# A change to a kernel

A Trainium2 kernel in raw Bass. Each change is traced through the code before it is run; then its result is given, and at the end why.

## The inputs

The reference program's inputs, by name, type and shape:

~~~text
L0_attn_x: float32 [1, 2048, 256]
L0_attn_W_qkv: float32 [256, 768]
L0_attn_W_o: float32 [256, 256]
L0_ffn_w_gate_up: float32 [2048, 256]
L0_ffn_w_proj: float32 [256, 1024]
L1_attn_Wq: float32 [256, 256]
L1_attn_bq: float32 [256]
L1_attn_Wk: float32 [256, 256]
L1_attn_bk: float32 [256]
L1_attn_Wv: float32 [256, 256]
L1_attn_bv: float32 [256]
L1_attn_Wo: float32 [256, 256]
L1_attn_bo: float32 [256]
L1_ffn_w_gate: float32 [256, 1024]
L1_ffn_w_up: float32 [256, 1024]
L1_ffn_w_down: float32 [1024, 256]
~~~

## The kernel

This version passes the check below. Parts that the changes do not touch are left out, as marked.

~~~python
from collections import namedtuple
from contextlib import ExitStack
import numpy as np
import concourse.bass as bass
from concourse import mybir
F32 = mybir.dt.float32
F32R = mybir.dt.float32r
BF16 = mybir.dt.bfloat16
ALU = mybir.AluOpType
ACT = mybir.ActivationFunctionType
AX = mybir.AxisListType
P = 128
TOK = 2048
D = 256
NT = TOK // P
BLK = 512
NB = TOK // BLK
TPB = BLK // P
KD = D // P
HEADS = 16
HD = D // HEADS
HID = 4 * D
NCH = HID // P
GCH = 4
GROUP = 64
HG = 4
NG = HEADS // HG
VW = 32
NPAIR = HEADS // 2
HALF = P // 2
Q_PARTS = (0, 0, 1)
K_PARTS = (0, 1, 0)
SECS = len(Q_PARTS)
XROW = 2 * HD
MROWS = 3
# ... lines 36 to 38 left out
def ds(a, n):
    return bass.ds(a, n)
def named(g, nc, prefix, names):
    sems = [nc.alloc_semaphore(name=f"{prefix}_{n}") for n in names.split()]
    g.sems += sems
    return namedtuple("Semaphores", names)(*sems)
class Shared:
    pass
def recycle(nc, g):
    nc.all_engine_barrier()
    nc.clear_and_free_semaphores(g.sems)
    nc.all_engine_barrier()
    g.sems = []
# ... lines 52 to 56 left out
def is_first(b):
    return isinstance(b, int) and b == 0
# ... lines 59 to 109 stand in the diff
        ones = ctx.enter_context(nc.sbuf_tensor("set_ones", [P, P], BF16))
        sc = ctx.enter_context(nc.sbuf_tensor("set_scale", [P, NW], BF16))
        SL = 4
# ... lines 113 to 127 stand in the diff
            e.wait_ge(s.xin, 80)
        @block.gpsimd
        def _(e):
            e.memset(g.mhalf[:, :], -0.5)
            e.memset(g.one_col[:, :], 1.0).then_inc(s.misc, 1)
            e.wait_ge(s.misc, 1)
            for c in range(n):
                cs = slice(c * C, (c + 1) * C)
                e.wait_ge(s.wh, c + 1)
# ... lines 137 to 142 stand in the diff
            for c in range(n):
                part = 2 * HID // C
                if c % part == 0:
                    e.wait_ge([s.w0, s.w1, s.w2][c // part], 16)
# ... lines 147 to 152 stand in the diff
            for c in range(n):
                e.wait_ge(s.ab, c + 1)
                if c >= 4:
# ... lines 156 to 161 stand in the diff
            e.tensor_copy(g.identb[:, :], g.ident[:, :])
            e.tensor_copy(ones[:, :], g.cst[:, P + BLK:2 * P + BLK]).then_inc(s.cst, 1)
            for c in range(n):
                cs = slice(c * C, (c + 1) * C)
                h = c % SL
                e.wait_ge(s.sums, c + 1)
                e.tensor_scalar(sc[:, cs], g.ps[:, c % 4, :], 1.0 / GROUP, 1e-8, ALU.mult, ALU.max).then_inc(s.sc, 1)
                if c >= SL:
                    e.wait_ge(s.done, c - SL + 1)
                e.tensor_scalar(what[:, h, :], wb[:, cs], 0.0, 2.0, ALU.is_gt, ALU.mult).then_inc(s.neg, 1)
                e.wait_ge(s.sc, c + 1)
                e.scalar_tensor_tensor(out=mag[:, h, :], in0=sc[:, cs], scalar=257.0 / 512.0, in1=ab[:, cs],
                                       op0=ALU.mult, op1=ALU.is_lt).then_inc(s.big, 1)
                e.wait_ge(s.big, c + 1)
                e.tensor_tensor(mag[:, h, :], mag[:, h, :], sc[:, cs], ALU.mult).then_inc(s.mag, 1)
                e.wait_ge(s.mag, c + 1)
# ... lines 178 to 227 stand in the diff
        if ternary:
            sq = sb("sq", [P, 2, BLK], F32)
            ssq = sb("ssq", [P, 2, BLK], F32)
# ... lines 231 to 235 left out
        else:
            ab = sb("abs", [P, 2, GCH, BLK], F32)
            win = sb("win", [P, 6, BLK], BF16)
            rank = sb("rank", [P, GCH, BLK], BF16)
            w_up = [t[:, :].rearrange("p (k h) -> p k h", k=KD) for t in (g.wgu_h, g.wgu_l)]
            w_dn = [t[:, :].rearrange("p (c d) -> p c d", c=NCH) for t in (g.wdn_h, g.wdn_l)]
            terms = [(0, 0), (0, 1), (1, 0)]
# ... lines 243 to 248 stand in the diff
            def gate_up(b, c):
                n = b * NCH + c
                if not (is_first(b) and c < 3) and c != 1:
                    e.wait_ge(s.mul, n - 1 if c in (0, NCH - 1) else n - 2)
                if ternary and c == 4 and not is_first(b):
                    e.wait_ge(s.ms, b)
# ... lines 255 to 262 stand in the diff
                ins.then_inc(s.gu, 1)
            def down(b, u, tiles=range(TPB)):
                e.wait_ge(s.hlo, b * NCH + u * GCH + GCH)
                if u == 0 and not is_first(b):
                    e.wait_ge(s.res, b)
                for j in tiles:
                    todo = [(i, w, x) for i in range(GCH) for w, x in terms]
                    for q, (i, w, x) in enumerate(todo):
                        ins = e.matmul(g.ps[:, 6 + j // 2, (j % 2) * D:(j % 2 + 1) * D], hp[x][:, u, i, j * P:(j + 1) * P],
                                       w_dn[w][:, u * GCH + i, :], start=u == 0 and q == 0 and j % 2 == 0,
                                       stop=u == 1 and q == len(todo) - 1, skip_group_check=True)
                if j == TPB - 1:
                    ins.then_inc(s.dn if u else s.dnh, 1)
            def squares(b, last):
                e.wait_ge(s.sqc, b * NCH + NCH)
                e.wait_ge(s.mul, last)
                for j in range(TPB):
                    for u in range(2):
# ... lines 281 to 291 stand in the diff
                    if ternary:
                        if c == 2 and not is_first(b):
# ... lines 294 to 297 left out
                    elif not is_first(b):
                        if c == 4:
                            down(b - 1, 0)
                        if c == NCH - 2 and not is_last(b):
# ... lines 302 to 312 stand in the diff
            down(NB - 1, 1)
        @block.scalar
        def _(e):
            def silu(b, c):
                n = b * NCH + c
                e.wait_ge(s.gu, n + 1)
                if not (is_first(b) and c < 2):
                    e.wait_ge(s.mul, n - 1)
                e.activation(sil[:, c % 2, :], g.ps[:, slots[c], :], ACT.Silu).then_inc(s.silu, 1)
            def hi(b, c):
# ... lines 323 to 327 left out
            def side(b, c):
                n = b * NCH + c
                e.wait_ge(s.mul, n + 1)
                if ternary:
# ... lines 332 to 334 left out
                    e.activation(sq[:, c % 2, :], h32[:, c // GCH, c % GCH, :], ACT.Square).then_inc(s.sq, 1)
                else:
                    if not is_first(b):
                        e.wait_ge(s.hlo, n - NCH + 1)
# ... lines 339 to 345 stand in the diff
                    if c:
# ... lines 347 to 359 stand in the diff
                for i in range(NCH):
                    hi(NB - 1, i)
        @block.vector
        def _(e):
            def multiply(b, c):
                n = b * NCH + c
                e.wait_ge(s.silu, n + 1)
                if not is_first(b):
                    e.wait_ge(s.sq if ternary else s.keep, n - NCH + 1)
                e.tensor_tensor(h32[:, c // GCH, c % GCH, :], sil[:, c % 2, :], g.ps[:, slots[c] + 1, :],
                                ALU.mult).then_inc(s.mul, 1)
            def lo(b, c):
# ... lines 372 to 374 left out
            PAIRS = [(0, 1), (0, 2), (0, 3), (1, 2), (1, 3), (2, 3)]
            def choose(b, u, i):
# ... lines 377 to 379 left out
                if i < 2:
                    for q in range(3 * i, 3 * i + 3):
                        ins = e.tensor_tensor(win[:, q, :], ab[:, u, PAIRS[q][0], :], ab[:, u, PAIRS[q][1], :], ALU.is_ge)
# ... lines 383 to 399 left out
            def mean_squares(b):
                e.wait_ge(s.sqs, b + 1)
                e.tensor_scalar(ms[:, :], g.ps[:, TB, 0:TPB], 4.0 / HID, 4.0 * RMS_EPS, ALU.mult, ALU.add).then_inc(s.ms, 1)
            def residual(b):
# ... lines 404 to 406 left out
                for j in range(TPB):
                    xt = g.x[:, ds(b * TPB + j, 1), :].rearrange("p a d -> p (a d)")
                    ins = e.scalar_tensor_tensor(out=xt, in0=g.ps[:, 6 + j // 2, (j % 2) * D:(j % 2 + 1) * D],
                                                 scalar=inv[:, j:j + 1] if ternary else 0.5, in1=xt, op0=ALU.mult, op1=ALU.add)
# ... lines 411 to 417 stand in the diff
                        if c:
                            lo(b, c - 1)
                        elif not is_first(b):
                            lo(b - 1, NCH - 1)
                        if c == 2 and not is_first(b):
                            mean_squares(b - 1)
                        if c == 6 and not is_first(b):
                            residual(b - 1)
                    elif c >= GCH:
# ... lines 427 to 440 stand in the diff
                mean_squares(NB - 1)
            else:
                for i in range(GCH):
# ... lines 444 to 447 left out
            e.wait_ge(s.res, NB)
        @block.gpsimd
        def _(e):
            def lo(b, c):
                e.wait_ge(s.hhi, b * NCH + c + 1)
                e.tensor_tensor(hl[:, c // GCH, c % GCH, :], hs[:, c // GCH, c % GCH, :],
                                hh[:, c // GCH, c % GCH, :].bitcast(F32), ALU.subtract).then_inc(s.hlo, 1)
            def sum_squares(b, u):
                for i in range(1, GCH):
                    n = b * NCH + u * GCH + i
                    e.wait_ge(s.sq, n + 1)
                    if i == 1:
                        if u == 0 and not is_first(b):
                            e.wait_ge(s.sqs, b)
                        e.tensor_tensor(ssq[:, u, :], sq[:, 0, :], sq[:, 1, :], ALU.add).then_inc(s.sqc, 2)
# ... lines 463 to 468 stand in the diff
            def body(b):
# ... lines 470 to 486 stand in the diff
            else:
                for i in range(NCH):
                    lo(NB - 1, i)
        if out is not None:
            @block.sync
            def _(e):
                for b in range(NB):
                    e.wait_ge(s.res, b + 1)
                    e.dma_start(out.rearrange("(t p) d -> p t d", p=P)[:, b * TPB:(b + 1) * TPB, :],
                                g.x[:, b * TPB:(b + 1) * TPB, :]).then_inc(s.out, 16)
                e.wait_ge(s.out, 16 * NB)
        else:
            @block.sync
            def _(e):
                fetch(e, s.next, ahead)
                e.wait_ge(s.next, 16 * len(ahead))
Projections = namedtuple("Projections", "tensor scalar vector gpsimd sync load_k queries_stored parts_stored keys_loaded "
                         "pairs_read values_read")
def projections(nc, g, name, rope, a, sb, splits, small):
# ... lines 506 to 513 stand in the diff
    C = 1024
    splits = [(splits[0], wqkv_h, wqkv_l), (splits[1], g.wo_h, g.wo_l)]
    pieces = [(i, c, min(C, raw.shape[1] - c)) for i, (raw, _, _) in enumerate(splits) for c in range(0, raw.shape[1], C)]
    first_pieces = sum(1 for i, _, _ in pieces if i == 0)
# ... lines 518 to 520 left out
    if rope:
        brow_raw = spare[0:HALF // 2 + 1, 6, :]
# ... lines 523 to 529 stand in the diff
    tab = [s.tab0, s.tab1] if rope else []
    def section(sec):
# ... lines 532 to 537 left out
            return own[:, q, :, :]
        return own[:, q, :, :] if q < NS - 4 else spare[:, 2 * (q - NS + 4):2 * (q - NS + 5), :].bitcast(F32R)
# ... lines 540 to 548 stand in the diff
                    e.wait_ge(s.za, 2 * (b * NM + m - 1))
                if not rope and not is_first(b):
                    e.wait_ge(s.r1, (b - 1) * NM + m + 1)
                for swapped in range(2 if rope else 1):
# ... lines 553 to 575 stand in the diff
                if j % 2:
# ... lines 577 to 583 stand in the diff
        for b in range(NB):
            body(b)
    def scalar(e):
        def body(b):
            for m in range(NM):
# ... lines 589 to 591 left out
                    e.wait_ge(s.qk, b * NM + m + 1)
                if b * NM + m >= NS:
# ... lines 594 to 600 stand in the diff
                             g.ps[:, 6 + v, :].rearrange("p (j h d) -> p j h d", j=2, d=HD), ACT.Copy).then_inc(s.vev, 1)
# ... lines 602 to 608 stand in the diff
    def vector(e, first_maxima):
        def rotate(b, m):
# ... lines 611 to 623 left out
        def remainder(b, m):
            e.wait_ge(s.p0, b * NM + m + 1)
            e.tensor_tensor(parts(b, m)[:, 1, :], z[:, m % 2, :] if rope else g.ps[:, 2 + m, :],
                            parts(b, m)[:, 0, :].bitcast(F32), ALU.subtract).then_inc(s.r1, 1)
        def body(b):
            for m in range(NM):
# ... lines 630 to 660 stand in the diff
            e.tensor_scalar(g.brow[:, :], one.broadcast_to([HALF // 2 + 1, 2 * D]), 0.0, None, ALU.mult).then_inc(s.brow, 1)
            e.wait_ge(s.sm, 16 * len(small))
# ... lines 663 to 666 left out
            e.tensor_tensor(g.brow[low, :], brow_raw[low, :], g.brow[low, :].bitcast(F32), ALU.subtract).then_inc(s.brow, 1)
            e.wait_ge(s.wlo, len(pieces))
        for b in range(NB):
            body(b)
    def gpsimd(e):
        e.memset(g.v[:, :, :, HD:HD + 1], 1.0).then_inc(s.vinit, 1)
        def body(b):
            if not is_last(b):
                pool_rstd(e, g, s, b + 1)
# ... lines 676 to 682 stand in the diff
        for c in range(NM // 2, NM):
            e.wait_ge(cp[slot(b, c)], stored(b, c))
        for sec in range(SECS):
            src = a["qk_scratch"][K_PARTS[sec], 1, :, ds(b * BLK, BLK)].rearrange("(h r d) t -> r d h t", r=2, d=HD)
            for r in range(2):
                row = r * HALF + section(sec)
                e.dma_start(g.kt[row:row + HD, :, ds(b * BLK, BLK)].bitcast(F32), src[r]).then_inc(kl[b], 16)
    def sync(e, first_queries):
# ... lines 691 to 693 left out
        for dst, src in small:
# ... lines 695 to 701 left out
        for b in range(NB):
# ... lines 703 to 708 left out
            for m in range(NM):
                e.wait_ge(s.r1, b * NM + m + 1)
                dst = a["qk_scratch"][:, m // 2, m % 2 * P:(m % 2 + 1) * P, b * BLK:(b + 1) * BLK]
# ... lines 712 to 739 left out
def attention_phase(nc, g, name, rope, a, qx, splits, small):
    names = "ql qnext qrest amm mx cfin cm cp ct ctc cdma st ex pv ose ot ri"
    with ExitStack() as ctx:
        s = named(g, nc, name, names)
        def sb(n, shape, dt, c=ctx):
            return c.enter_context(nc.sbuf_tensor(f"{name}_{n}", shape, dt))
# ... lines 746 to 759 left out
        SB, OB = 3, 7
        QLOAD = (2 * SECS + 2) * 16
        STEPS = [(qb, hg) for qb in range(NB) for hg in range(NG)]
# ... lines 763 to 765 left out
        for qb, _ in STEPS:
# ... lines 767 to 805 left out
        def ahead(i):
            return range(sum(AHEAD[:i]), sum(AHEAD[:i + 1]))
        block = ctx.enter_context(nc.Block())
        @block.tensor
        def _(e):
# ... lines 811 to 931 left out
        def _(e):
            ring = 0
            read = 0
            def maxima(k, bank=None):
                nonlocal ring, read
                st, qb, p, t, c, w = max_item(k)
                if bank is None:
                    bank = slot_bank(ring)
# ... lines 940 to 989 left out
        def _(e):
            kv.gpsimd(e)
            cr = crow[:, :, :].rearrange("p t (r a h) -> p a h r t", r=2, a=MROWS)
            whole, rest = [t[:, :, :].rearrange("p (h r) t -> p h r t", r=2) for t in (cneg, crem)]
            for st in range(NS):
                e.wait_ge(s.cm, st + 1)
                if st:
                    e.wait_ge(s.ct, st)
                e.tensor_copy(cr[:, 0], whole).then_inc(s.cp, 1)
                e.wait_ge(s.cp, 3 * st + 1)
                e.tensor_tensor(rest, whole, cr[:, 0], ALU.subtract).then_inc(s.cp, 1)
                e.wait_ge(s.cp, 3 * st + 2)
                e.tensor_copy(cr[:, 1], rest).then_inc(s.cp, 1)
                e.wait_ge(s.cp, 3 * st + 3)
                e.tensor_tensor(cr[:, 2], rest, cr[:, 1], ALU.subtract).then_inc(s.cfin, 1)
        @block.scalar
        def _(e):
# ... lines 1007 to 1047 left out
        def _(e):
            def load_q(qb, hg, n, loaded):
                pairs, toks = slice(hg // 2, (hg + n) // 2), slice(qb * BLK, (qb + 1) * BLK)
                for sec in range(SECS):
                    src = a["qk_scratch"][Q_PARTS[sec], 0, hg * HD:(hg + n) * HD, toks].rearrange("(h r d) t -> r d h t", r=2, d=HD)
# ... lines 1053 to 1088 left out
                    load_q(qb + 1, hg * HG, HG, s.ql)
            e.wait_ge(s.cdma, 32 * NS)
# ... lines 1091 to 1096 stand in the diff
        wo = [t[:, :].rearrange("p (k n) -> p k n", k=KD) for t in (g.wo_h, g.wo_l)]
        yp = [yh, yl]
        C = 1024
        splits = [(loads[0][2], g.wgu_h, g.wgu_l), (loads[1][2], g.wdn_h, g.wdn_l)] if loads else []
        cuts = [(i, slice(c, c + C)) for i, (raw, _, _) in enumerate(splits) for c in range(0, raw.shape[1], C)]
        block = ctx.enter_context(nc.Block())
        @block.tensor
        def _(e):
            yv = g.y[:, :, :].rearrange("p (b a t) c -> p b a t c", b=NB, a=NG)
            def transposes(b):
                if b >= 2:
                    e.wait_ge(s.xlo, (b - 1) * KD)
                for a in range(NG):
                    k, r = a // (NG // KD), a % (NG // KD) * HG * HD
                    for j in range(TPB):
                        ins = e.matmul(g.ps[r:r + HG * HD, 2 * (b % 2) + k, j * P:(j + 1) * P], yv[:, b, a, j, :],
                                       g.ident[:, :], start=True, stop=True)
                ins.then_inc(s.tr, 1)
            def project(b):
                e.wait_ge(s.xlo, b * KD + KD)
                for j in range(TPB):
                    if b:
                        e.wait_ge(s.res, (b - 1) * TPB + j + 1)
                    todo = [(k, w, x) for k in range(KD) for w, x in [(0, 0), (0, 1), (1, 0)]]
                    for q, (k, w, x) in enumerate(todo):
                        ins = e.matmul(g.ps[:, 4 + j, 0:D], yp[x][:, b % 2, k, j * P:(j + 1) * P], wo[w][:, k, :],
                                       start=q == 0, stop=not bias and q == len(todo) - 1)
                    if bias:
                        ins = e.matmul(g.ps[:, 4 + j, 0:D], g.one_row[:, :], g.brow[:, D:2 * D], start=False, stop=True)
                    ins.then_inc(s.o, 1)
            transposes(0)
            for b in range(NB):
# ... lines 1129 to 1134 stand in the diff
                e.wait_ge(s.tr, b + 1)
                if b >= 2:
                    e.wait_ge(s.o, (b - 1) * TPB)
                for k in range(KD):
                    e.activation(yh[:, b % 2, k, :], g.ps[:, 2 * (b % 2) + k, :], ACT.Copy).then_inc(s.xhi, 1)
                if loads and b >= 2:
                    e.wait_ge((s.w0, s.w1)[b - 2], 16)
                    for i, cut in cuts:
# ... lines 1143 to 1150 stand in the diff
                e.tensor_tensor(lo[:, cut], raw[:, cut], hi[:, cut].bitcast(F32), ALU.subtract).then_inc(s.wlo, 1)
            if cuts:
                e.wait_ge(s.wlo, len(cuts))
        @block.vector
        def _(e):
            def low_parts(b):
                for k in range(KD):
                    e.wait_ge(s.xhi, b * KD + k + 1)
                    e.tensor_tensor(yl[:, b % 2, k, :], g.ps[:, 2 * (b % 2) + k, :], yh[:, b % 2, k, :].bitcast(F32),
                                    ALU.subtract).then_inc(s.xlo, 1)
            low_parts(0)
# ... lines 1162 to 1171 stand in the diff
            for i, sem in enumerate([s.w0, s.w1] if loads else []):
                fetch(e, sem, loads[i:i + 1])
            if loads:
                e.wait_ge(s.w0, 16)
                e.wait_ge(s.w1, 16)
def build(nc, a, out):
    with ExitStack() as ctx:
        def sb(n, shape, dt, c=ctx):
            return c.enter_context(nc.sbuf_tensor(n, shape, dt))
        g = Shared()
# ... lines 1182 to 1187 stand in the diff
        g.identb = sb("identb", [P, P], BF16)
        g.mhalf, g.one_col, g.one_row = sb("mhalf", [P, TPB], F32), sb("one_col", [P, 1], F32), sb("one_row", [HALF // 2 + 1, P], F32R)
        g.stats, g.mv = sb("stats", [P, TPB, 6], F32), sb("mv", [P, TPB, 2], F32)
        g.var, g.rstd, g.fence = sb("var", [P, TPB], F32), sb("rstd", [P, TPB], F32), sb("fence", [P, 4], F32)
        g.y = sb("y", [P, NB * NG * TPB, HG * HD], F32)
        raw = g.y[:, :, :].rearrange("p a c -> p (a c)")
        def kmajor(ap):
            return ap.rearrange("(k p) n -> p k n", p=P)
# ... lines 1196 to 1199 left out
        def attention(name, rope, c):
# ... lines 1201 to 1206 left out
            with ExitStack() as c2:
                g.kt = sb(f"{name}_kt", [P, NPAIR, TOK], F32R, c2)
                attention_phase(nc, g, f"{name}_att", rope, a, a["qx_rope"] if rope else a["qx_alibi"],
                                [raw[:, 0:n], raw[:, n:n + KD * D]],
                                [(g.bqk[:, :], a["b_qk"])] if rope else [])
        def ffn_weights(c, tag):
# ... lines 1213 to 1235 stand in the diff
                raw_up, raw_down = sb("raw_up2", [P, KD * 2 * HID], F32, c2), sb("raw_down2", [P, NCH * D], F32, c2)
                project_phase(nc, g, "l1_out", True, [gate_up_load[:2] + (raw_up[:, :],), down_load + (raw_down[:, :],)])
            ffn_phase(nc, g, "ffn1b", False, out)
def shape_constants():
    f32 = np.float32
    bf = np.dtype("bfloat16")
    ident = np.eye(P, dtype=f32)
# ... lines 1243 to 1267 left out
def kernel(**inputs):
# ... lines 1269 to 1293 left out
    a["qk_scratch"] = nc.dram_tensor("qk_scratch", (2, 2, D, TOK), F32, kind="Internal").ap()
# ... lines 1295 to 1300 left out
~~~

## The check

Each version is built for the chip and then run in the instruction-level simulator with its race detector on. The run must end, and the outputs must be finite and agree with the reference within bounds. A version can fail by a data race, a semaphore race, a deadlock, NaN or inf, wrong values, a read of memory that it has not written, or a refusal by the build. The simulator fills memory that was never written with NaN and refuses most reads of bytes that still belong to an earlier tile. The race detector takes semaphore waits and drains, with what follows from them, as order. Queue order serves between TensorE's matmuls and transposes, except in the row-tile case below; on another engine it does not order a compute instruction's write after an earlier compute instruction's read, whatever the distance. It also counts as data races, when nothing orders them, two engines on one PSUM bank and 32-partition quadrant, reads included; two matmuls from different row tiles of one tiling mode into one bank and quadrant; and two Pool instructions in which different Q7 cores both read or both write the same 16 partitions, the cores being counted from each operand's start partition. A wait on an engine's compute instruction covers its earlier compute instructions. Most reads of SBUF or PSUM bytes last written under another tensor's name are refused, padding included.

## Change 1, to the kernel above

~~~diff
--- before.py
+++ after.py
@@ -59,51 +59,48 @@
 def is_last(b):
     return isinstance(b, int) and b == NB - 1
 LN_SEMS = "stat aggr var rstd xn tr xhi xlo"
-def dve_stats(e, g, s, b):
+def dve_stats(e, g, s, n, b):
     for j in range(TPB):
         ins = e.bn_stats(g.stats[:, j, :], g.x[:, ds(b * TPB + j, 1), :].rearrange("p a d -> p (a d)"))
     ins.then_inc(s.stat, 1)
-    e.wait_ge(s.stat, b + 1)
+    e.wait_ge(s.stat, n)
     e.tensor_copy(g.fence[:, 0:1], g.stats[:, 0, 0:1])
     for j in range(TPB):
         ins = e.bn_aggr(g.mv[:, j, :], g.stats[:, j, :])
     ins.then_inc(s.aggr, 1)
-    e.wait_ge(s.aggr, b + 1)
+    e.wait_ge(s.aggr, n)
     e.tensor_scalar(g.var[:, :], g.mv[:, :, 1], LN_EPS, None, ALU.add).then_inc(s.var, 1)
-def dve_normalise(e, g, s, b):
-    e.wait_ge(s.rstd, b + 1)
-    if not is_first(b):
-        e.wait_ge(s.tr, b)
+def dve_normalise(e, g, s, n, b):
+    e.wait_ge(s.rstd, n)
+    if not (isinstance(n, int) and n == 1):
+        e.wait_ge(s.tr, n - 1)
     for j in range(TPB):
         ins = e.tensor_scalar(g.xn[:, j, :], g.x[:, ds(b * TPB + j, 1), :].rearrange("p a d -> p (a d)"),
                               g.mv[:, j, 0:1], g.rstd[:, j:j + 1], ALU.subtract, ALU.mult)
     ins.then_inc(s.xn, 1)
-def dve_layernorm(e, g, s, b):
-    dve_stats(e, g, s, b)
-    dve_normalise(e, g, s, b)
-def pool_rstd(e, g, s, b):
-    e.wait_ge(s.var, b + 1)
+def pool_rstd(e, g, s, n):
+    e.wait_ge(s.var, n)
     e.tensor_tensor(g.rstd[:, :], g.var[:, :], g.mhalf[:, :], ALU.pow).then_inc(s.rstd, 1)
-def pe_transpose(e, g, s, b, src, bank=0):
+def pe_transpose(e, g, s, n, bank):
+    e.wait_ge(s.xn, n)
     for k in range(KD):
         for j in range(TPB):
-            ins = e.transpose(g.ps[:, bank + k, j * P:(j + 1) * P], src(j, k), g.ident[:, :])
+            ins = e.transpose(g.ps[:, bank + k, j * P:(j + 1) * P], g.xn[:, j, k * P:(k + 1) * P], g.ident[:, :])
     ins.then_inc(s.tr, 1)
-def act_hi(e, g, s, b, bank=0, half=None):
-    e.wait_ge(s.tr, b + 1)
-    xh = g.xh if half is None else g.xh[:, half]
+def act_hi(e, g, s, n, bank, xh=None):
+    e.wait_ge(s.tr, n)
     for k in range(KD):
-        e.activation(xh[:, k, :], g.ps[:, bank + k, :], ACT.Copy).then_inc(s.xhi, 1)
-def dve_lo(e, g, s, b, bank=0, half=None):
-    xh, xl = (g.xh, g.xl) if half is None else (g.xh[:, half], g.xl[:, half])
+        e.activation((xh or g.xh)[:, k, :], g.ps[:, bank + k, :], ACT.Copy).then_inc(s.xhi, 1)
+def dve_lo(e, g, s, n, bank, xh=None, xl=None):
     for k in range(KD):
-        e.wait_ge(s.xhi, b * KD + k + 1)
-        e.tensor_tensor(xl[:, k, :], g.ps[:, bank + k, :], xh[:, k, :].bitcast(F32), ALU.subtract).then_inc(s.xlo, 1)
+        e.wait_ge(s.xhi, (n - 1) * KD + k + 1)
+        e.tensor_tensor((xl or g.xl)[:, k, :], g.ps[:, bank + k, :], (xh or g.xh)[:, k, :].bitcast(F32),
+                        ALU.subtract).then_inc(s.xlo, 1)
 def setup_phase(nc, g, a):
     NW = KD * 2 * HID + NCH * D
     C = 512
     with ExitStack() as ctx:
-        s = named(g, nc, "set", "cst xin w0 w1 w2 wb ab sums sc big neg mag wh df done misc")
+        s = named(g, nc, "set", "cst xin x0 w0 w1 w2 wb ab sums sc big neg mag wh df done misc")
         raw = ctx.enter_context(nc.sbuf_tensor("set_raw", [P, NW], F32))
         wb = ctx.enter_context(nc.sbuf_tensor("set_wb", [P, NW], BF16))
         ab = ctx.enter_context(nc.sbuf_tensor("set_abs", [P, NW], BF16))
@@ -113,15 +110,19 @@
         mag = ctx.enter_context(nc.sbuf_tensor("set_mag", [P, SL, C], BF16))
         what = ctx.enter_context(nc.sbuf_tensor("set_what", [P, SL, C], BF16))
         n = NW // C
+        ln = named(g, nc, "set_ln", LN_SEMS)
         block = ctx.enter_context(nc.Block())
         @block.sync
         def _(e):
             e.dma_start(g.cst[:, :], a["consts"]).then_inc(s.cst, 16)
+            xv = a["x"].rearrange("(t p) d -> p t d", p=P)
             for k, sem in enumerate([s.w0, s.w1]):
                 e.dma_start(raw[:, k * 2 * HID:(k + 1) * 2 * HID], a["w_gu"][k * P:(k + 1) * P, :]).then_inc(sem, 16)
+                if k == 0:
+                    e.dma_start(g.x[:, 0:TPB, :], xv[:, 0:TPB, :]).then_inc(s.x0, 16)
             e.dma_start(raw[:, KD * 2 * HID:].rearrange("p (c d) -> p c d", c=NCH),
                         a["w_pj"].rearrange("(c p) d -> p c d", p=P)).then_inc(s.w2, 16)
-            e.dma_start(g.x[:, :, :], a["x"].rearrange("(t p) d -> p t d", p=P)).then_inc(s.xin, 16)
+            e.dma_start(g.x[:, TPB:, :], xv[:, TPB:, :]).then_inc(s.xin, 16)
             e.dma_start(g.tri[:, :], a["tri"]).then_inc(s.xin, 16)
             for to, of in [("kx", "in_kx"), ("qx_alibi", "in_qx_alibi"), ("qx_rope", "in_qx_rope")]:
                 e.dma_start(a[to], a[of]).then_inc(s.xin, 16)
@@ -137,6 +138,8 @@
                 e.tensor_tensor(what[:, c % SL, :], what[:, c % SL, :], wb[:, cs], ALU.subtract).then_inc(s.df, 1)
                 e.wait_ge(s.df, c + 1)
                 e.tensor_tensor(g.wt[:, cs], wb[:, cs], what[:, c % SL, :], ALU.add).then_inc(s.done, 1)
+                if c == 4:
+                    pool_rstd(e, g, ln, 1)
             e.wait_ge(s.done, n)
         @block.scalar
         def _(e):
@@ -147,6 +150,7 @@
                 e.activation(wb[:, c * C:(c + 1) * C], raw[:, c * C:(c + 1) * C], ACT.Copy).then_inc(s.wb, 1)
                 e.wait_ge(s.wb, c + 1)
                 e.activation(ab[:, c * C:(c + 1) * C], wb[:, c * C:(c + 1) * C], ACT.Abs).then_inc(s.ab, 1)
+            act_hi(e, g, ln, 1, 4)
         @block.tensor
         def _(e):
             e.wait_ge(s.cst, 17)
@@ -156,6 +160,8 @@
                     e.wait_ge(s.sc, c - 3)
                 e.matmul(g.ps[:, c % 4, :], ones[:, :], ab[:, c * C:(c + 1) * C],
                          start=True, stop=True).then_inc(s.sums, 1)
+                if c == n - 2:
+                    pe_transpose(e, g, ln, 1, 4)
         @block.vector
         def _(e):
             e.wait_ge(s.cst, 16)
@@ -178,50 +184,29 @@
                 e.wait_ge(s.neg, c + 1)
                 e.scalar_tensor_tensor(out=what[:, h, :], in0=what[:, h, :], scalar=-1.0, in1=mag[:, h, :],
                                        op0=ALU.add, op1=ALU.mult).then_inc(s.wh, 1)
+                if c == 3:
+                    e.wait_ge(s.x0, 16)
+                    dve_stats(e, g, ln, 1, 0)
+                if c == 6:
+                    dve_normalise(e, g, ln, 1, 0)
+                if c == n - 2:
+                    dve_lo(e, g, ln, 1, 4)
 def fetch(e, sem, loads):
     for dram, dims, raw in loads:
         e.dma_start(raw.rearrange("p (k n) -> p k n", k=dims[0]), dram).then_inc(sem, 16)
-def split_phase(nc, g, name, splits, loads=(), small=()):
-    with ExitStack() as ctx:
-        s = named(g, nc, name, "w hi lo sm")
-        C = 1024
-        block = ctx.enter_context(nc.Block())
-        def pieces():
-            for i, (raw, _, _) in enumerate(splits):
-                w = raw.shape[1]
-                for c in range(0, w, C):
-                    yield i, c, min(C, w - c)
-        @block.sync
-        def _(e):
-            fetch(e, s.w, loads)
-            for dst, src in small:
-                e.dma_start(dst, src).then_inc(s.sm, 16)
-            if small:
-                e.wait_ge(s.sm, 16 * len(small))
-        @block.scalar
-        def _(e):
-            for i, c, m in pieces():
-                if loads and i == len(splits) - len(loads) and c == 0:
-                    e.wait_ge(s.w, 16 * len(loads))
-                raw, hi, _ = splits[i]
-                e.activation(hi[:, c:c + m], raw[:, c:c + m], ACT.Copy).then_inc(s.hi, 1)
-        @block.vector
-        def _(e):
-            for q, (i, c, m) in enumerate(pieces()):
-                raw, hi, lo = splits[i]
-                e.wait_ge(s.hi, q + 1)
-                e.tensor_tensor(lo[:, c:c + m], raw[:, c:c + m], hi[:, c:c + m].bitcast(F32), ALU.subtract).then_inc(s.lo, 1)
-            e.wait_ge(s.lo, q + 1)
-def ffn_phase(nc, g, name, ternary, out=None, ahead=()):
+def ffn_phase(nc, g, name, ternary, out=None, ahead=(), split=None):
     names = LN_SEMS + " gu silu mul hhi hlo dnh dn res"
     names += " sq sqc sqs ms inv" if ternary else " abs cmp sum rank keep"
     names += " out" if out is not None else " next"
+    names += " whi wlo" if split else ""
+    def feeds(b):
+        return out is None or not is_last(b)
+    def following(b):
+        return 0 if is_last(b) else b + 1
     with ExitStack() as ctx:
         s = named(g, nc, name, names)
         def sb(n, shape, dt):
             return ctx.enter_context(nc.sbuf_tensor(f"{name}_{n}", shape, dt))
-        g.xh, g.xl = sb("xh", [P, KD, BLK], F32R), sb("xl", [P, KD, BLK], F32R)
-        g.xn = sb("xn", [P, TPB, D], F32)
         h32 = sb("h", [P, 2, GCH, BLK], F32)
         hh, hl = sb("hh", [P, 2, GCH, BLK], F32R), sb("hl", [P, 2, GCH, BLK], F32R)
         sil = sb("silu", [P, 2, BLK], F32)
@@ -243,6 +228,11 @@
             hs = ab
         slots, TB = (0, 2, 4, 0, 2, 4, 0, 4), 2
         xp, hp = [g.xh, g.xl], [hh, hl]
+        WP = 2 * BLK // GCH
+        def weight_piece(b, c):
+            if is_last(b):
+                return [t[:, c * WP:(c + 1) * WP] for t in split[1]]
+            return [t[:, ds(b * NCH * WP - NCH * WP + c * WP, WP)] for t in split[0]]
         block = ctx.enter_context(nc.Block())
         @block.tensor
         def _(e):
@@ -255,8 +245,8 @@
                 for half in range(2):
                     col = half * HID + c * P
                     for k in range(KD):
-                        if c == 0 and half == 0:
-                            e.wait_ge(s.xlo, b * KD + k + 1)
+                        if c == 0 and half == 0 and not is_first(b):
+                            e.wait_ge(s.xlo, b * KD - KD + k + 1)
                         for q, (w, x) in enumerate(terms):
                             ins = e.matmul(g.ps[:, slots[c] + half, :], w_up[w][:, k, col:col + P], xp[x][:, k, :],
                                            start=k == 0 and q == 0, stop=k == KD - 1 and q == len(terms) - 1)
@@ -281,11 +271,6 @@
                         ins = e.matmul(g.ps[:, TB, j:j + 1], ssq[:, u, j * P:(j + 1) * P], g.one_col[:, :],
                                        start=j == 0 and u == 0, stop=u == 1, skip_group_check=True)
                 ins.then_inc(s.sqs, 1)
-            def transposes(b):
-                e.wait_ge(s.xn, b + 1)
-                if not is_first(b):
-                    e.wait_ge(s.mul, b * NCH - 3)
-                pe_transpose(e, g, s, b, lambda j, k: g.xn[:, j, k * P:(k + 1) * P], TB)
             def body(b):
                 for c in range(NCH):
                     gate_up(b, c)
@@ -302,11 +287,12 @@
                             down(b - 1, 1, range(TPB // 2))
                         if c == NCH - 1:
                             down(b - 1, 1, range(0 if is_last(b) else TPB // 2, TPB))
-                    if c == NCH - 2 and not is_last(b):
-                        transposes(b + 1)
-            transposes(0)
+                    if c == NCH - 2 and feeds(b):
+                        e.wait_ge(s.mul, b * NCH + NCH - 3)
+                        pe_transpose(e, g, s, b + 1, TB)
             blocks_of(e, body)
             if ternary:
+                e.wait_ge(s.xlo, NB * KD)
                 squares(NB - 1, NB * NCH - 3)
             else:
                 down(NB - 1, 0)
@@ -339,7 +325,7 @@
                     e.activation(ab[:, c // GCH, c % GCH, :], h32[:, c // GCH, c % GCH, :], ACT.Abs).then_inc(s.abs, 1)
             def body(b):
                 for c in range(NCH):
-                    if c == NCH - 1 and not is_last(b):
+                    if c == NCH - 1 and feeds(b):
                         e.wait_ge(s.gu, b * NCH + NCH)
                         act_hi(e, g, s, b + 1, TB)
                     silu(b, c)
@@ -347,13 +333,19 @@
                         side(b, c - 1)
                     elif not is_first(b):
                         side(b - 1, NCH - 1)
+                    if split and not is_first(b):
+                        if c == 0 and not isinstance(b, int):
+                            e.wait_ge(s.next, 16)
+                        if c == 0 and is_last(b):
+                            e.wait_ge(s.next, 32)
+                        raw, hi_part, _ = weight_piece(b, c)
+                        e.activation(hi_part, raw, ACT.Copy).then_inc(s.whi, 1)
                     if not ternary and c == 0 and not is_first(b):
                         for i in range(GCH):
                             hi(b - 1, i)
                     if not ternary and c == GCH and not is_first(b):
                         for i in range(GCH):
                             hi(b - 1, GCH + i)
-            act_hi(e, g, s, 0, TB)
             blocks_of(e, body)
             side(NB - 1, NCH - 1)
             if not ternary:
@@ -411,7 +403,7 @@
                 ins.then_inc(s.res, 1)
             def body(b):
                 for c in range(NCH):
-                    if c == NCH - 1 and not is_last(b):
+                    if c == NCH - 1 and feeds(b):
                         dve_lo(e, g, s, b + 1, TB)
                     multiply(b, c)
                     if ternary:
@@ -427,14 +419,14 @@
                         choose(b, 0, c - GCH)
                     elif not is_first(b):
                         choose(b - 1, 1, c)
-                    if not is_last(b) and c == 1:
-                        dve_stats(e, g, s, b + 1)
-                    if not is_last(b) and c == (3 if ternary else 5):
-                        dve_normalise(e, g, s, b + 1)
+                    if feeds(b) and c == 1:
+                        if is_last(b):
+                            e.wait_ge(s.res, 1)
+                        dve_stats(e, g, s, b + 1, following(b))
+                    if feeds(b) and c == (3 if ternary else 5):
+                        dve_normalise(e, g, s, b + 1, following(b))
                 if not ternary and not is_first(b) and not is_last(b):
                     residual(b - 1)
-            dve_layernorm(e, g, s, 0)
-            dve_lo(e, g, s, 0, TB)
             blocks_of(e, body)
             if ternary:
                 lo(NB - 1, NCH - 1)
@@ -463,6 +455,11 @@
                     else:
                         e.wait_ge(s.sqc, n)
                         e.tensor_tensor(ssq[:, u, :], ssq[:, u, :], sq[:, i % 2, :], ALU.add).then_inc(s.sqc, 1)
+            def split_low(b, pieces):
+                for c in pieces:
+                    raw, hi_part, lo_part = weight_piece(b, c)
+                    e.wait_ge(s.whi, (b - 1) * NCH + c + 1)
+                    e.tensor_tensor(lo_part, raw, hi_part.bitcast(F32), ALU.subtract).then_inc(s.wlo, 1)
             def inverse(b):
                 e.wait_ge(s.ms, b + 1)
                 e.tensor_tensor(inv[:, :], ms[:, :], g.mhalf[:, :], ALU.pow).then_inc(s.inv, 1)
@@ -470,17 +467,20 @@
                 if not ternary and not is_first(b):
                     for c in range(GCH):
                         lo(b - 1, c)
-                if not is_last(b):
+                if feeds(b):
                     pool_rstd(e, g, s, b + 1)
                 if ternary:
                     sum_squares(b, 0)
+                    if split and not is_first(b):
+                        split_low(b, range(GCH))
                     if not is_first(b):
                         inverse(b - 1)
                     sum_squares(b, 1)
+                    if split and not is_first(b):
+                        split_low(b, range(GCH, NCH))
                 elif not is_first(b):
                     for c in range(GCH, NCH):
                         lo(b - 1, c)
-            pool_rstd(e, g, s, 0)
             blocks_of(e, body)
             if ternary:
                 inverse(NB - 1)
@@ -506,8 +506,7 @@
     NS = 6
     names = LN_SEMS + " sm whi wlo qk p0 r1 v vev vtab vinit cp0 cp1 cp2 cp3 cp4 cp5 kl0 kl1 kl2 kl3" + (" za zc tab0 tab1 brow" if rope else "")
     s = named(g, nc, name, names)
-    g.xn = sb("xn", [P, TPB, D], F32)
-    g.xh, g.xl = sb("xh", [P, 2, KD, BLK], F32R), sb("xl", [P, 2, KD, BLK], F32R)
+    xh, xl = [g.xh, sb("xh", [P, KD, BLK], F32R)], [g.xl, sb("xl", [P, KD, BLK], F32R)]
     n_w = KD * (5 if rope else 3) * D
     wqkv_h, wqkv_l = sb("w_h", [P, n_w], F32R), sb("w_l", [P, n_w], F32R)
     NM = 4
@@ -523,7 +522,7 @@
         small = small + [(brow_raw[0:1, :], a["b_row"]), (brow_raw[low, :], a["b_row"])]
         z, zb, cs = spare[:, 0:2, :], spare[:, 2:4, :], spare[:, 4:8, :].rearrange("p (b t) n -> p b t n", b=2)
     wq = [t[:, :].rearrange("p (k n) -> p k n", k=KD) for t in (wqkv_h, wqkv_l)]
-    xp = [g.xh, g.xl]
+    xp = [xh, xl]
     terms = [(0, 0), (0, 1), (1, 0)]
     cp = [s.cp0, s.cp1, s.cp2, s.cp3, s.cp4, s.cp5]
     kl = [s.kl0, s.kl1, s.kl2, s.kl3]
@@ -540,9 +539,6 @@
     def stored(b, m):
         return 16 * ((b * NM + m) // NS + 1)
     def tensor(e, first_products):
-        def transposes(b):
-            e.wait_ge(s.xn, b + 1)
-            pe_transpose(e, g, s, b, lambda j, k: g.xn[:, j, k * P:(k + 1) * P])
         def body(b):
             for m in range(NM):
                 if rope and not (is_first(b) and m < 2):
@@ -553,23 +549,23 @@
                     col = swapped * 3 * D + m * P
                     bank = 2 + 2 * (m % 2) + swapped if rope else 2 + m
                     for k in range(KD):
-                        if m == 0 and not swapped:
-                            e.wait_ge(s.xlo, b * KD + k + 1)
+                        if m == 0 and not swapped and not is_first(b):
+                            e.wait_ge(s.xlo, b * KD - KD + k + 1)
                         for q, (w, x) in enumerate(terms):
-                            ins = e.matmul(g.ps[:, bank, :], wq[w][:, k, col:col + P], xp[x][:, b % 2, k, :],
+                            ins = e.matmul(g.ps[:, bank, :], wq[w][:, k, col:col + P], xp[x][b % 2][:, k, :],
                                            start=k == 0 and q == 0, stop=k == KD - 1 and q == len(terms) - 1)
                 ins.then_inc(s.qk, 1)
                 if is_last(b):
                     first_products(m)
                 elif m == 2:
-                    transposes(b + 1)
+                    pe_transpose(e, g, s, b + 1, 0)
             if not is_first(b):
                 e.wait_ge(s.vev, 2 * b)
             for j in range(TPB):
                 dst = g.ps[:, 6 + j // 2, (j % 2) * D:(j % 2 + 1) * D]
                 todo = [(k, w, x) for k in range(KD) for w, x in terms]
                 for q, (k, w, x) in enumerate(todo):
-                    ins = e.matmul(dst, xp[x][:, b % 2, k, j * P:(j + 1) * P], wq[w][:, k, 2 * D:3 * D],
+                    ins = e.matmul(dst, xp[x][b % 2][:, k, j * P:(j + 1) * P], wq[w][:, k, 2 * D:3 * D],
                                    start=q == 0, stop=not rope and q == len(todo) - 1)
                 if rope:
                     ins = e.matmul(dst, g.one_row[:, :], g.brow[:, 0:D], start=False, stop=True)
@@ -577,7 +573,6 @@
                     ins.then_inc(s.v, 1)
                 if is_last(b):
                     first_products(NM + j)
-        transposes(0)
         e.wait_ge(s.wlo, first_pieces)
         if rope:
             e.wait_ge(s.brow, 4)
@@ -594,7 +589,7 @@
                     e.wait_ge(cp[slot(b, m)], stored(b, m) - 16)
                 e.activation(parts(b, m)[:, 0, :], z[:, m % 2, :] if rope else g.ps[:, 2 + m, :], ACT.Copy).then_inc(s.p0, 1)
                 if m == 2 and not is_last(b):
-                    act_hi(e, g, s, b + 1, half=(b + 1) % 2)
+                    act_hi(e, g, s, b + 1, 0, xh[(b + 1) % 2])
             for v in range(2):
                 e.wait_ge(s.v, b * 2 + v + 1)
                 e.activation(g.v[:, b * TPB + 2 * v:b * TPB + 2 * v + 2, :, 0:HD],
@@ -602,7 +597,6 @@
         for i, c, m in pieces:
             raw, hi, _ = splits[i]
             e.activation(hi[:, c:c + m], raw[:, c:c + m], ACT.Copy).then_inc(s.whi, 1)
-        act_hi(e, g, s, 0, half=0)
         e.wait_ge(s.wlo, len(pieces))
         for b in range(NB):
             body(b)
@@ -630,31 +624,29 @@
                 if rope:
                     rotate(b, m)
                     if m == NM - 1 and not is_last(b):
-                        dve_lo(e, g, s, b + 1, half=(b + 1) % 2)
+                        dve_lo(e, g, s, b + 1, 0, xh[(b + 1) % 2], xl[(b + 1) % 2])
                     if m:
                         remainder(b, m - 1)
                 else:
                     remainder(b, m)
                     if m == 2 and not is_last(b):
-                        dve_lo(e, g, s, b + 1, half=(b + 1) % 2)
+                        dve_lo(e, g, s, b + 1, 0, xh[(b + 1) % 2], xl[(b + 1) % 2])
                 if not is_last(b) and m == 0:
-                    dve_normalise(e, g, s, b + 1)
+                    dve_normalise(e, g, s, b + 1, b + 1)
                 if is_last(b):
                     first_maxima(m)
             if rope:
                 remainder(b, NM - 1)
             if b + 2 < NB:
-                dve_stats(e, g, s, b + 2)
+                dve_stats(e, g, s, b + 2, b + 2)
             if is_last(b):
                 for j in range(TPB):
                     first_maxima(NM + j)
-        dve_layernorm(e, g, s, 0)
         for q, (i, c, m) in enumerate(pieces):
             raw, hi, lo = splits[i]
             e.wait_ge(s.whi, q + 1)
             e.tensor_tensor(lo[:, c:c + m], raw[:, c:c + m], hi[:, c:c + m].bitcast(F32), ALU.subtract).then_inc(s.wlo, 1)
-        dve_lo(e, g, s, 0, half=0)
-        dve_stats(e, g, s, 1)
+        dve_stats(e, g, s, 1, 1)
         if rope:
             one = g.one_col[0:HALF // 2 + 1, :]
             e.tensor_copy(g.one_row[:, :], one.broadcast_to([HALF // 2 + 1, P]))
@@ -676,7 +668,6 @@
             for m in range(NM if rope else 0):
                 e.wait_ge(s.za, 2 * (b * NM + m + 1))
                 e.tensor_tensor(z[:, m % 2, :], z[:, m % 2, :], zb[:, m % 2, :], ALU.add).then_inc(s.zc, 1)
-        pool_rstd(e, g, s, 0)
         for b in range(NB):
             body(b)
     def load_k(e, b):
@@ -1091,6 +1082,7 @@
 def project_phase(nc, g, name, bias, loads=()):
     with ExitStack() as ctx:
         s = named(g, nc, name, "tr xhi xlo o res" + (" w0 w1 whi wlo" if loads else ""))
+        ln = named(g, nc, name + "_ln", LN_SEMS)
         def sb(n, shape, dt):
             return ctx.enter_context(nc.sbuf_tensor(f"{name}_{n}", shape, dt))
         yh, yl = sb("yh", [P, 2, KD, BLK], F32R), sb("yl", [P, 2, KD, BLK], F32R)
@@ -1129,6 +1121,8 @@
                 if b < NB - 1:
                     transposes(b + 1)
                 project(b)
+                if b == NB - 2:
+                    pe_transpose(e, g, ln, 1, 0)
         @block.scalar
         def _(e):
             for b in range(NB):
@@ -1143,8 +1137,11 @@
                         if i == b - 2:
                             raw, hi, _ = splits[i]
                             e.activation(hi[:, cut], raw[:, cut], ACT.Copy).then_inc(s.whi, 1)
+                if b == NB - 1:
+                    act_hi(e, g, ln, 1, 0)
         @block.gpsimd
         def _(e):
+            pool_rstd(e, g, ln, 1)
             for q, (i, cut) in enumerate(cuts):
                 raw, hi, lo = splits[i]
                 e.wait_ge(s.whi, q + 1)
@@ -1162,10 +1159,17 @@
             for b in range(NB):
                 if b < NB - 1:
                     low_parts(b + 1)
+                else:
+                    dve_lo(e, g, ln, 1, 0)
                 for j in range(TPB):
                     e.wait_ge(s.o, b * TPB + j + 1)
                     xt = g.x[:, b * TPB + j, :]
                     e.tensor_tensor(xt, g.ps[:, 4 + j, 0:D], xt, ALU.add).then_inc(s.res, 1)
+                if b == 0:
+                    e.wait_ge(s.res, TPB)
+                    dve_stats(e, g, ln, 1, 0)
+                if b == 1:
+                    dve_normalise(e, g, ln, 1, 0)
             e.wait_ge(s.res, NB * TPB)
         @block.sync
         def _(e):
@@ -1182,6 +1186,7 @@
         g.sems = []
         g.ps = ctx.enter_context(nc.psum_tensor("psum", [P, 8, 512], F32))
         g.x = sb("x_resident", [P, NT, D], F32)
+        g.xh, g.xl, g.xn = sb("xh", [P, KD, BLK], F32R), sb("xl", [P, KD, BLK], F32R), sb("xn", [P, TPB, D], F32)
         g.cst = sb("consts", [P, 2 * P + BLK], F32)
         g.tri = sb("tri", [P, 4 * P], BF16)
         g.ident = g.cst[:, 0:P]
@@ -1213,23 +1218,22 @@
             g.wgu_h, g.wgu_l = sb(f"wgu_h{tag}", [P, KD * 2 * HID], F32R, c), sb(f"wgu_l{tag}", [P, KD * 2 * HID], F32R, c)
             g.wdn_h, g.wdn_l = sb(f"wdn_h{tag}", [P, NCH * D], F32R, c), sb(f"wdn_l{tag}", [P, NCH * D], F32R, c)
         gate_up_load = (kmajor(a["w_gu1"]), (KD, 2 * HID), raw)
+        down_load = (kmajor(a["w_dn1"]), (NCH, D))
         with ExitStack() as c:
             g.wt = sb("w_ternary", [P, KD * 2 * HID + NCH * D], F32R, c)
             setup_phase(nc, g, a)
             ffn_phase(nc, g, "ffn0a", True, ahead=attention_loads(False))
             attention("l0", False, c)
             project_phase(nc, g, "l0_out", False)
-            ffn_phase(nc, g, "ffn0b", True, ahead=[gate_up_load])
-        recycle(nc, g)
-        with ExitStack() as c:
-            down_load = (kmajor(a["w_dn1"]), (NCH, D))
             with ExitStack() as c2:
                 ffn_weights(c2, 1)
                 with ExitStack() as c3:
                     raw_down = sb("raw_down1", [P, NCH * D], F32, c3)
-                    split_phase(nc, g, "ffn1w", [(raw, g.wgu_h, g.wgu_l), (raw_down[:, :], g.wdn_h, g.wdn_l)],
-                                loads=[down_load + (raw_down[:, :],)])
+                    ffn_phase(nc, g, "ffn0b", True, ahead=[gate_up_load, down_load + (raw_down[:, :],)],
+                              split=[(raw, g.wgu_h, g.wgu_l), (raw_down[:, :], g.wdn_h, g.wdn_l)])
+                recycle(nc, g)
                 ffn_phase(nc, g, "ffn1a", False, ahead=attention_loads(True))
+        with ExitStack() as c:
             attention("l1", True, c)
             ffn_weights(c, 2)
             with ExitStack() as c2:
~~~

### Trace

1. The hunks, in order.
   - LN helpers take a count `n` apart from block `b`; `xh`/`xl` become arguments.
   - `setup_phase`: new `s.x0`, `ln` semaphores, x load split in two, LN of block 0 on banks 4 and 5.
   - `split_phase` is removed.
   - `ffn_phase`: `split`, `whi`/`wlo`, `feeds`, `following`, `weight_piece`; the LN of block 0 leaves the start and a further LN enters the last block (TB = banks 2, 3).
   - `projections`: `xh`/`xl` become lists starting with `g.xh`/`g.xl`; first LN removed.
   - `project_phase`: `ln` semaphores and an LN of block 0 on banks 0 and 1.
   - `build`: global `g.xh, g.xl, g.xn`; ffn0b gets two `ahead` loads and a `split`; `recycle` and the weights' scope move.

2. Setup, progress. n = 6144/512 = 12. Vector c=3 waits `s.x0` 16, which one DMA raises, then runs the statistics. Pool c=4 runs `pool_rstd(…, 1)`. Does Vector c=6 wait on Pool in a cycle? `dve_normalise` waits `rstd` 1, which Pool gives after its c=4 work, and that needs `wh` 5, already given. PE c=10 waits `xn` 1 and `sc` 7, both earlier. Vector c=10 waits `xhi`, from ACT's `act_hi` after its 12 pieces, which need only the loads. No cycle.

3. Setup, memory. PE's `e.wait_ge(s.cst, 17)` covers the identity. Banks 4 and 5 are apart from `c % 4`. `g.mhalf` is set on Pool before the wait on `s.misc`. Is `xl` finished when the block ends? Vector's c=11 instructions follow `dve_lo`; Pool's c=11 waits `wh` 12, and `e.wait_ge(s.done, n)` follows. That closes it. The remaining x tiles go to disjoint bytes under `s.xin`, still five DMAs for the wait at 80.

4. ffn counts. Block 0 no longer waits `xlo`; b=1 waits `b * KD - KD + k + 1` = 1, 2. The producer inside b=0 is LN count n=1 for block 1, so `xhi` is 1, 2 and `xlo` 1, 2. The middle trip b=2 waits 3, 4. With `out is None`, b=3 makes a fourth LN, n=4, of block 0, and `if is_last(b): e.wait_ge(s.res, 1)` orders it after residual(0). `xn` is rewritten after `s.tr` 3. PE's mul wait in TB is `b*8+5`, the old value for b+1. In the ternary tail, `e.wait_ge(s.xlo, NB * KD)` = 8 keeps `squares` off bank 2 until the LN read it. `g.xh` is overwritten only after `gu` reaches b*8+8, so gate/up has read it. These close.

5. Projections. b=0 uses `xh[0] = g.xh`, filled before the phase. b=1 uses the local tensor, b=2 goes back to `g.xh`. `dve_stats(e, g, s, 1, 1)` uses count 1; `b + 2` gives 2 and 3; `pool_rstd(b+1)` matches 1 to 3. For b=1, `act_hi(…, 2, 0, xh[0])` waits `tr` 2, from PE after block 0's products in PE order. Closed.

6. project_phase. The LN transposes follow `project(2)` on PE, and `project(2)` waits `xlo` 6, so ACT and Vector have finished with banks 0 and 1 for b=2; `transposes(3)` uses 2 and 3. Vector b=0 waits `s.res` TPB = 4 before the statistics of block 0. Pool's `pool_rstd` comes first and blocks only until Vector's `var`; the split pieces after it hold nothing the early trips need. The last `res` wait covers `dve_lo`. Closed.

7. Split pieces. WP = 2*512/4 = 256. b=1 takes columns 0 to 2047, b=2 2048 to 4095, and b=3 takes 0 to 2047 of raw_down: 4096 and 2048 columns, exactly the tensors. `ds` receives 0 for b=1. ACT increments `whi` by 8 per block, and Pool waits `(b-1)*8+c+1`. Pool's `split_low(0..3)` sits after `sum_squares(b, 0)` and before `inverse(b-1)`. ACT reaches c=3 without `inv`, so nothing cycles. The Pool remainders finish before `inverse(NB - 1)`, whose `s.inv` the last residual needs; that covers `wlo`, which has no wait of its own.

8. Who guarantees the raw bytes? `fetch(e, s.next, ahead)` with `ahead=[gate_up_load, down_load + (raw_down[:, :],)]` issues two DMAs back to back:
   `e.dma_start(raw.rearrange(…), dram).then_inc(sem, 16)`.
   Both name the one semaphore `s.next`. Sync waits only afterwards, for 32. ACT waits
   `if c == 0 and not isinstance(b, int): e.wait_ge(s.next, 16)`
   and reads `raw` alone. Is 16 necessarily the gate/up load's? The first moves 128*16 KiB = 2 MiB, the second 1 MiB, and nothing waits between them. The Trainium skill's DMA page says completion is not FIFO per issuing engine, and that with two DMAs in flight on one semaphore a wait for the first's share can be met by the second's engine completions. So 16 can come from raw_down's load, or from a mix, while `raw` is still being written.

9. Could anything else order it? The compute in block 0 takes time but is no semaphore order with the DMA. No other wait in the printed ACT code concerns `s.next` before b=3's 32. The setup loads use `s.w0, s.w1, s.w2` apart, and project_phase `s.w0, s.w1`; the old split waited for the whole of `s.w`. The wait at 16 is the one partial wait. That `blocks_of` passes a non-integer b for the middle trips rests on left-out lines, but `is_first` and `is_last` test `isinstance(b, int)`, and if every b were an integer ACT would read `raw` at b=1 with no wait at all. Either way the load is not properly ordered; with the loop form the fault is an ambiguous wait.

10. Remaining: `recycle` follows ffn0b's end, with barriers on both sides, so the semaphores are cleared when idle. SBUF in ffn0b: 48 KiB of weights, 24 of w_ternary, 8 of raw_down, 48 of h/hh/hl, 12 of silu/sq/ssq, 16 x, 16 y and 12 for the new globals make 184 KiB plus small tensors and the left-out lines; the full total cannot be formed, and it leaves room under about 208 KiB.

11. Weighing. The LN hand-overs and split counts close. The wait on `s.next` at 16, with two outstanding DMAs both adding 16, is present on every schedule as an ambiguous wait and is met when ffn0b's middle blocks start. The forecast is a semaphore race; the data race on `raw` is its consequence. What would weaken it is a detector that orders DMAs on one queue, which the Trainium skill does not support.

Verdict before the run: it fails with a semaphore race (chance of passing: 13 in 100).

### Result

The version failed with a semaphore race.

~~~text
SemaphoreRace: Activation (I-22801) waits for semaphore $226 ffn0b_next >= 16, which can be met by SP (I-11225) (incremented it to 16) and also by SP (I-11226) (incremented it to 32): on hardware the wait may pass after either.
~~~

## Trying a fix

Step 8 found it. SP I-11225 and I-11226 are the two `fetch` DMAs on `ffn0b_next`; Activation's wait at 16 counts only the first. The second's increment must be ordered after the first's completion, which a Sync wait between loads supplies without another semaphore.

~~~diff
--- before.py
+++ after.py
@@ -499,6 +499,7 @@
             @block.sync
             def _(e):
-                fetch(e, s.next, ahead)
-                e.wait_ge(s.next, 16 * len(ahead))
+                for i in range(len(ahead)):
+                    fetch(e, s.next, ahead[i:i + 1])
+                    e.wait_ge(s.next, 16 * (i + 1))
 Projections = namedtuple("Projections", "tensor scalar vector gpsimd sync load_k queries_stored parts_stored keys_loaded "
                          "pairs_read values_read")
~~~

The `raw_down` load is now issued only after Sync has seen 16, so its increments follow those that Activation counts, and 16 means that `raw` has landed. Totals stay 16 and 32, and no semaphore or SBUF bytes are added. Sync waits only on DMAs already issued, so no cycle arises. `attention_loads` likely returns a list, which slicing needs. The main risk is a second fault in the later phases, which the stopped run had not reached. Chance of passing: 86 in 100.

The patched version passed the check.

The pass confirms that issuing the second load after Sync sees 16 clears the race; the patched version was not run on a chip. The fault is cured, with more order than needed: every FFN phase without `out` now waits after each load before it issues the next, even where the printed lines wait only for the total. How many loads `attention_loads` gives, and that it returns something that can be sliced, rests on left-out lines. "must be ordered after the first's completion" is too strong: separate semaphores would also serve. The forecast's list was a guess at left-out lines.

## Why change 1 failed

The rule comes from the Trainium skill's page on DMA: up to 16 engines finish independently, so two DMAs in flight on one semaphore can fill a count for each other. Before the change, `ffn0b` had one load, and `split_phase` waited `e.wait_ge(s.w, 16 * len(loads))`, the full total.

A chip can be harmed. The skill page reports stale partitions on trn2 from this same arithmetic, and here ACT could copy bytes of `raw` not yet landed. This kernel on a chip: not run.

The trace in hindsight. The forecast was right. Step 8 decided it. The result settles step 9's doubt about `blocks_of`: the wait at 16 was emitted. Step 9's "The wait at 16 is the one partial wait" is too wide if read across the kernel: setup's PE waits `e.wait_ge(s.cst, 17)` while Vector waits 16 there; among the waits on `s.next` it is the only one. Step 10's 184 KiB adds up from printed lines; only the full total needs left-out ones, as it says.

To carry over. When a phase's load list grows from one DMA to two on one semaphore, check every wait below the full total: unless the later load is ordered after the earlier one's completion or after that wait itself, such a wait does not tell which load has landed.
